# Multi-head cross-attention with RMS normalisation, rotary embedding and residual add

A Trainium2 kernel in raw Bass, and a series of changes to it. Each change is traced through the code, then its result is given.

The setup block walks one static list, `order`, on every engine: SP loads context tiles and weights, PE transposes them through three PSUM banks, and ACT and DVE split each transpose into a high and a low float16 part. The same list produces the scaled value rows and the rotated keys, which go to DRAM, and the factors in `scales` that later undo the gains. The attention block then runs 128 units, one per batch and group of four heads, as a software pipeline in which a slot at step `s` works on several units at different lags. Static slots surround a hardware loop, and the PSUM banks `a_ps`, `b_ps`, `o_ps` and `score_ps` are reused within slots and from slot to slot. Explicit semaphore counts order all engines, most waits naming a tile, turn or unit number.

## The inputs

The reference program's inputs, by name, type and shape:

~~~text
x: float32 [32, 512, 512]
ctx_1024: float32 [32, 77, 512]
L0_xattn_norm_w: float32 [512]
L0_xattn_Wq: float32 [512, 512]
L0_xattn_Wkv: float32 [1024, 512]
L0_xattn_Wo: float32 [512, 512]
~~~

## The kernel

This version passes the check below. Parts that the changes do not touch are left out, as marked.

~~~python
from contextlib import ExitStack
import concourse.bass as bass
from concourse import mybir
F32 = mybir.dt.float32
F16 = mybir.dt.float16
ALU = mybir.AluOpType
ACT = mybir.ActivationFunctionType
AX = mybir.AxisListType
ABSMAX = bass.bass_isa.ReduceOp.absmax
P = 128
B, T, D = 32, 512, 512
S = 77
H, HD = 16, 32
KT = D // P
TT = T // P
G = H * HD // P
J = P // HD
UNITS = B * G
NTOK = B * S
CT = (NTOK + P - 1) // P
KCHUNK = (T // S) * S
EPS = 1e-6
TINY = 1e-30
W_TOP = 64.0
H_GAIN = 64.0
Q_TOP = 0.125
Q_GAIN = Q_TOP / (W_TOP * H_GAIN)
K_TOP = 8.0
O_TOP = 256.0
STACK = 3 * HD + 2
FIRST, LAST = -3, B + 2
LOOP_FROM, LOOP_TO = 4, B - 4
LO_V = 1
SWAP = [(d + HD // 2) % HD for d in range(HD)]
C_ID, C_COSQ, C_SINQ = 0, P, P + T
C_COSK, C_SINK = P + 2 * T, P + 2 * T + S
C_END = P + 2 * T + 2 * S
# ... lines 38 to 54 left out
def wait_from_first(eng, sem, value):
    if not isinstance(value, int) or value > 0:
        eng.wait_ge(sem, value)
class Slot:
    def __init__(self, pair, parity, g, steady):
        self.pair, self.parity, self.g, self.steady = pair, parity, g, steady
        self.i = 2 * pair + parity
        self.s = 4 * self.i + g
    def has(self, lag):
        return self.steady or 0 <= self.s - lag < UNITS
    def batch_ok(self, ahead):
        return self.steady or 0 <= self.i + ahead < B
    def unit(self, lag):
        ahead, g = divmod(self.g - lag, G)
        return self.i + ahead, self.pair + (self.parity + ahead) // 2, (self.parity + ahead) % 2, g
    def batch(self, ahead):
        return self.i + ahead, self.pair + (self.parity + ahead) // 2, (self.parity + ahead) % 2
class Input:
    def __init__(self, nc, ctx, x, ident):
        sb = lambda name, shape, dt=F32: ctx.enter_context(nc.sbuf_tensor(name, shape, dt))
        sem = lambda name: ctx.enter_context(nc.semaphore(name))
# ... lines 76 to 94 left out
    def square(self, act, t):
        b, half, par, j = t.unit(-9)
        if j == 0:
            act.wait_ge(self.x_got[par], 16 * (half + 1))
        wait_from_first(act, self.squared, t.s + 9)
        wait_from_first(act, self.rstd_b, t.s + 6)
        self.nc.scalar.activation(self.junk[:, :], self.x_in[:, par, j, :], ACT.Square, scale=D ** -0.5 / H_GAIN,
                                  accum_out=self.sumsq[:, j:j + 1]).then_inc(self.squared, 1)
    def root(self, pool, t):
        b, half, par, j = t.unit(-9)
        pool.wait_ge(self.squared, t.s + 10)
        self.nc.gpsimd.tensor_tensor(self.mean_eps[:, j:j + 1], self.sumsq[:, j:j + 1], self.scaled_eps[:, :],
                                     ALU.add).then_inc(self.rstd_a, 1)
        pool.wait_ge(self.rstd_a, t.s + 10)
        wait_from_first(pool, self.normed, t.s + 6)
        self.nc.gpsimd.tensor_tensor(self.rstd[:, j:j + 1], self.mean_eps[:, j:j + 1], self.minus_half[:, :],
                                     ALU.pow).then_inc(self.rstd_b, 1)
    def normalise(self, act, t):
        b, half, par, j = t.unit(-8)
        act.wait_ge(self.rstd_b, t.s + 9)
        if j == 0:
            wait_from_first(act, self.turned, 4 * (b - 2) + 4)
        self.nc.scalar.activation(self.x_norm[:, par, j, :], self.x_in[:, par, j, :], ACT.Copy,
                                  scale=self.rstd[:, j:j + 1]).then_inc(self.normed, 1)
    def turn(self, pe, t, bank):
        b, half, par = t.batch(1)
        for j in range(TT):
            mm = self.nc.tensor.transpose(bank[:, j * P:(j + 1) * P],
                                          self.x_norm[:, par, j, t.g * P:(t.g + 1) * P], self.ident)
        mm.then_inc(self.turned, 1)
    def high(self, act, t, bank):
        b, half, par = t.batch(1)
        act.wait_ge(self.turned, t.s + 5)
        self.nc.scalar.activation(self.h_t[:, par, 0, t.g, :], bank[:, :], ACT.Copy).then_inc(self.h_hi, 1)
    def low(self, dve, t, bank):
        b, half, par = t.batch(1)
        dve.wait_ge(self.h_hi, t.s + 5)
        self.nc.vector.tensor_tensor(self.h_t[:, par, 1, t.g, :], bank[:, :], self.h_t[:, par, 0, t.g, :],
                                     ALU.subtract).then_inc(self.h_lo, 1)
def setup_block(nc, sb_keep, inp, x_ctx, norm_w, w_q, w_kv, w_o, consts_in, k_hi_dram, k_lo_dram, v_dram):
    consts, wq, wo, scales = sb_keep
    ident = consts[:, C_ID:C_ID + P]
    V, K, Q, O = range(4)
    mats = [w_kv[D:2 * D, :], w_kv[0:D, :], w_q, w_o]
    chunks = [(c, min(KCHUNK, NTOK - c)) for c in range(0, NTOK, KCHUNK)]
    k_items = [(q, m) for q in range(len(chunks)) for m in range(G)]
    NK = len(k_items)
    fill = [Slot(i // 2, i % 2, g, False) for i in range(FIRST, 0) for g in range(G)]
    LATE = 8
    CRING, NRING = 5, 3
    BANKS, DIAGS = 3, 4
    def tokens(t):
        return min(P, NTOK - t * P)
    order = [("square", 0), ("norm", 0), ("gain", V), ("turn", "c", 0, 0), ("square", 1), ("norm", 1), ("turn", "c", 1, 0)]
    order += [("turn", "w", V, k) for k in range(KT)] + [("square", 2), ("norm", 2), ("square", 3), ("gain", K)]
    beside = {t: [("turn", "w", K, t)] for t in range(KT)}
    for n in range(2 * KT):
        beside.setdefault(1 + n, []).append(("w_square", *divmod(n, KT)))
    for q, (c, cols) in enumerate(chunks):
        beside.setdefault(min((c + cols + P - 1) // P, CT - 1), []).append(("table", q))
    for t in range(CT):
        if t + 4 < CT:
            order.append(("square", t + 4))
        if t + 3 < CT:
            order.append(("norm", t + 3))
        if t < CT - LATE:
            order.append(("value", t))
        if t + 2 < CT:
            order.append(("turn", "c", t + 2, 0))
        order.append(("spread", t))
        order += beside.get(t, [])
    order.append(("scales",))
    late = {1: [("gain", Q)], 8: [("gain", O), ("undo",)]}
    for m, first in ((Q, 3), (O, 10)):
        for k in range(KT):
            late.setdefault(first + k, []).append(("turn", "w", m, k))
    for n in range(LATE):
        late.setdefault(NK - 1 - 3 * (LATE - 1 - n), []).append(("value", CT - LATE + n))
    for n in range(NK):
        order.append(("key", n))
        order += [("fill", fill[f]) for f in range(n * len(fill) // (NK - G), (n + 1) * len(fill) // (NK - G)) if f < len(fill)]
        order += late.get(n, [])
    turns = [step for step in order if step[0] == "turn"]
    number = {step: z for z, step in enumerate(turns)}
    with ExitStack() as ctx:
        sb = lambda name, shape, dt=F32: ctx.enter_context(nc.sbuf_tensor(name, shape, dt))
        sem = lambda name: ctx.enter_context(nc.semaphore(name))
        ps = lambda name, shape: ctx.enter_context(nc.psum_tensor(name, shape, F32))
        w_nat = sb("w_nat", [P, 2, KT, D])
        kv_t = sb("kv_t", [P, 2, 2, KT, D], F16)
        w_col = sb("w_col", [P, KT])
        q_col = sb("q_col", [P, KT])
        c_nat = sb("c_nat", [P, CRING, D])
        c_norm = sb("c_norm", [P, NRING, D])
        c_t = sb("c_t", [P, 2, KT, NTOK], F16)
        c_mean = sb("c_mean", [P, CT])
        c_floor = sb("c_floor", [P, CT])
        c_scale = sb("c_scale", [P, CT])
        c_size = sb("c_size", [P, CT])
        c_diag = sb("c_diag", [P, DIAGS, P])
# ... lines 195 to 258 left out
        def size(n):
            return chunks[k_items[n][0]][1]
        def key_sum(eng, do, n):
            eng.wait_ge(k_read, n + 1)
            eng.wait_ge(k_sin, n + 1)
            if n >= 2:
                eng.wait_ge(k_lo, n - 1)
            if n >= 1:
                eng.wait_ge(k_full, n)
            do.tensor_tensor(k_rot[:, n % 2, 0:size(n)], cos_part[:, n % 2, 0:size(n)],
                             sin_part[:, n % 2, 0:size(n)], ALU.add).then_inc(k_full, 1)
        @block.sync
        def _(sp):
            def load_w(m):
                if m >= 2:
                    sp.wait_ge(turned, number["turn", "w", m - 2, KT - 1] + 1)
                    sp.wait_ge(w_squared, 2 * KT)
                    sp.wait_ge(gained, m - 1)
                sp.dma_start(w_nat[:, m % 2, :, :], mats[m].rearrange("(t p) d -> p t d", p=P)).then_inc(w_in[m % 2], 16)
            def load_c(t):
                n = tokens(t)
                if t >= CRING:
                    sp.wait_ge(c_normed, t - CRING + 1)
                sp.dma_start(c_nat[0:n, t % CRING, :], x_ctx[t * P:t * P + n, :]).then_inc(c_in[t % CRING], 16)
            load_c(0)
            sp.dma_start(consts[:, C_ID:C_ID + P], consts_in[:, C_ID:C_ID + P]).then_inc(ident_in, 16)
# ... lines 285 to 287 left out
            load_w(K)
            sp.dma_start(w_col[:, :], norm_w.rearrange("(k p) -> p k", p=P), allow_slow_non_contiguous=True).then_inc(col_in, 16)
            for t in range(4, CT):
                load_c(t)
                if t == CRING:
                    sp.dma_start(consts[:, P:C_END], consts_in[:, P:C_END]).then_inc(const_in, 16)
            for b, m in enumerate((Q, O)):
                sp.dma_start(inp.x_in[:, b, :, :], inp.x_load[b]).then_inc(inp.x_got[b], 16)
                load_w(m)
            def store_keys(n):
                q, m = k_items[n]
                c, cols = chunks[q]
                rows = slice(m * P, (m + 1) * P)
                sp.wait_ge(k_hi, n + 1)
                sp.dma_start(k_hi_dram[rows, c:c + cols], k_part[:, n % 2, 0, 0:cols]).then_inc(k_out[n % 2], 16)
                sp.wait_ge(k_lo, n + 1)
                sp.dma_start(k_lo_dram[rows, c:c + cols], k_part[:, n % 2, 1, 0:cols]).then_inc(k_out[n % 2], 16)
            for step in order:
                if step[0] == "key" and step[1] >= 2:
                    store_keys(step[1] - 2)
                elif step[0] == "fill" and step[1].i == -1 and step[1].g == 0:
                    sp.wait_ge(inp.normed, TT)
                    sp.dma_start(inp.x_in[:, 0, :, :], inp.x_load[2]).then_inc(inp.x_got[0], 16)
            store_keys(NK - 2)
            store_keys(NK - 1)
            for n in range(2):
                sp.wait_ge(k_out[n], 32 * ((NK + 1 - n) // 2))
                sp.wait_ge(v_out[n], 16 * ((CT + 1 - n) // 2))
        @block.tensor
        def _(pe):
            pe.wait_ge(ident_in, 16)
            pe.wait_ge(set_ready, 6)
            for step in order:
                if step[0] == "turn":
                    z = number[step]
                    if z >= BANKS:
                        pe.wait_ge(lo_done, z - BANKS + 1)
                    _, what, m, k = step
                    if what == "w":
# ... lines 327 to 329 left out
                                                     w_nat[:, m % 2, t, k * P:(k + 1) * P], ident)
                    else:
                        t, n = m, tokens(m)
                        pe.wait_ge(c_normed, t + 1)
                        for k in range(KT):
                            mm = nc.tensor.transpose(tp[:, z % BANKS, k * P:k * P + n],
                                                     c_norm[0:n, t % NRING, k * P:(k + 1) * P], ident[0:n, 0:n])
                    mm.then_inc(turned, 1)
                elif step[0] == "spread":
                    t, n = step[1], tokens(step[1])
                    pe.wait_ge(c_diagonal, t + 1)
                    wait_from_first(pe, n_copied, t)
                    nc.tensor.matmul(hp[:, 0:n], ones[0:n, :], c_diag[0:n, t % DIAGS, 0:n],
                                     start=True, stop=True).then_inc(n_spread, 1)
                elif step[0] == "value":
                    t, rows = step[1], tokens(step[1])
                    last = max(number["turn", "c", t, 0], number["turn", "w", V, KT - 1])
                    pe.wait_ge(lo_done, last + 1)
                    if t >= 2:
                        pe.wait_ge(v_copied, t - 1)
                    for k in range(KT):
                        for h, w in ((0, 0), (0, 1), (1, 0)):
                            mm = nc.tensor.matmul(vp[0:rows, t % 2, :], c_t[:, h, k, t * P:t * P + rows],
                                                  kv_t[:, V, w, k, :], start=(k == 0 and h == 0 and w == 0),
                                                  stop=(k == KT - 1 and h == 1))
                    mm.then_inc(v_done, 1)
                elif step[0] == "key":
                    n = step[1]
                    q, m = k_items[n]
                    c, cols = chunks[q]
                    if n == 0:
                        pe.wait_ge(lo_done, number["turn", "c", CT - 1, 0] + 1)
                    if n >= 2:
                        pe.wait_ge(k_read, n - 1)
                    for k in range(KT):
                        for w, h in ((0, 0), (0, 1), (1, 0)):
                            mm = nc.tensor.matmul(kp[:, n % 2, 0:cols], kv_t[:, K, w, k, m * P:(m + 1) * P],
                                                  c_t[:, h, k, c:c + cols], start=(k == 0 and h == 0 and w == 0),
                                                  stop=(k == KT - 1 and w == 1))
                    mm.then_inc(k_done, 1)
                elif step[0] == "fill" and step[1].batch_ok(1):
                    t = step[1]
                    if t.g == 0:
                        pe.wait_ge(inp.normed, TT)
                        pe.wait_ge(n_copied, CT)
                    wait_from_first(pe, inp.h_lo, t.s + 4)
                    inp.turn(pe, t, hp)
        def item(step):
            z = number[step]
            _, what, m, k = step
            src = tp[:, z % BANKS, :]
            if what == "c":
                n = tokens(m)
                src = src.rearrange("p (k n) -> p k n", k=KT)[:, :, 0:n]
                return src, [c_t[:, part, :, m * P:m * P + n] for part in range(2)], None
            dst = [(kv_t[:, m, part, k, :] if m in (V, K) else (wq, wo)[m - Q][:, part, k, :]) for part in range(2)]
            return src, dst, (q_col[:, k:k + 1] if m == Q else gain[:, m:m + 1])
        @block.scalar
        def _(act):
            taken = []
            def square(sem, rows, src, dst, scale):
                if taken:
                    act.wait_ge(taken[-1], taken.count(taken[-1]))
                nc.scalar.activation(s_junk[0:rows, :], src, ACT.Square, scale=scale, accum_out=dst).then_inc(sem, 1)
                taken.append(sem)
            def key_high(n):
                act.wait_ge(scaled, 1)
                act.wait_ge(k_full, n + 1)
                if n >= 2:
                    act.wait_ge(k_out[n % 2], 32 * (n // 2))
                nc.scalar.activation(k_part[:, n % 2, 0, 0:size(n)], k_rot[:, n % 2, 0:size(n)], ACT.Copy,
                                     scale=k_gain[:, :]).then_inc(k_hi, 1)
            act.wait_ge(set_ready, 6)
            for step in order:
                if step[0] == "square":
                    t, n = step[1], tokens(step[1])
                    act.wait_ge(c_in[t % CRING], 16 * (t // CRING + 1))
                    square(c_squared, n, c_nat[0:n, t % CRING, :], c_mean[0:n, t:t + 1], D ** -0.5 / H_GAIN)
                elif step[0] == "turn":
                    src, dst, scale = item(step)
                    act.wait_ge(turned, number[step] + 1)
                    if step[1] == "w":
                        act.wait_ge(gained, step[2] + 1)
                    nc.scalar.activation(dst[0], src, ACT.Copy, scale=1.0 if scale is None else scale).then_inc(hi_done, 1)
                elif step[0] == "w_square":
                    _, m, t = step
# ... lines 416 to 421 left out
                elif step[0] == "value":
# ... lines 423 to 425 left out
                    if t >= 2:
                        act.wait_ge(v_out[t % 2], 16 * (t // 2))
                    nc.scalar.activation(v_row[0:rows, t % 2, :], vp[0:rows, t % 2, :], ACT.Copy,
                                         scale=c_size[0:rows, t:t + 1]).then_inc(v_copied, 1)
                    act.wait_ge(v_copied, t + 1)
                    act.dma_start(v_dram[t * P:t * P + rows, :], v_row[0:rows, t % 2, :]).then_inc(v_out[t % 2], 16)
                elif step[0] == "key" and step[1] >= 1:
                    key_high(step[1] - 1)
# ... lines 434 to 486 left out
        def _(dve):
            done = [0]
            def link(instruction):
                done[0] += 1
                instruction.then_inc(step_done, 1)
                dve.wait_ge(step_done, done[0])
            def key_low(n):
                dve.wait_ge(k_hi, n + 1)
                nc.vector.scalar_tensor_tensor(out=k_part[:, n % 2, 1, 0:size(n)], in0=k_rot[:, n % 2, 0:size(n)],
                                               scalar=k_gain[:, :], in1=k_part[:, n % 2, 0, 0:size(n)],
                                               op0=ALU.mult, op1=ALU.subtract).then_inc(k_lo, 1)
            nc.vector.memset(ones[:, :], 1.0).then_inc(set_ready, 1)
            dve.wait_ge(ident_in, 16)
            for step in order:
                if step[0] == "turn":
                    src, dst, scale = item(step)
                    dve.wait_ge(hi_done, number[step] + 1)
                    if scale is None:
                        nc.vector.tensor_tensor(dst[1], src, dst[0], ALU.subtract).then_inc(lo_done, 1)
                    else:
                        nc.vector.scalar_tensor_tensor(out=dst[1], in0=src, scalar=scale, in1=dst[0],
                                                       op0=ALU.mult, op1=ALU.subtract).then_inc(lo_done, 1)
                elif step[0] == "gain":
                    m = step[1]
# ... lines 511 to 523 left out
                        link(last)
                        last = nc.vector.tensor_scalar(q_col[:, :], w_col[:, :], gain[:, m:m + 1], None, ALU.mult)
                    last.then_inc(gained, 1)
                elif step[0] == "norm":
                    t, n = step[1], tokens(step[1])
                    dve.wait_ge(c_rooted, t + 1)
                    if t >= NRING:
                        dve.wait_ge(turned, number["turn", "c", t - NRING, 0] + 1)
                    nc.vector.tensor_scalar(c_norm[0:n, t % NRING, :], c_nat[0:n, t % CRING, :], c_scale[0:n, t:t + 1], None,
                                            ALU.mult).then_inc(c_normed, 1)
                    nc.vector.reciprocal(c_size[0:n, t:t + 1], c_scale[0:n, t:t + 1]).then_inc(c_sized, 1)
                    dve.wait_ge(c_sized, t + 1)
                    if t >= DIAGS:
                        dve.wait_ge(n_spread, t - DIAGS + 1)
                    nc.vector.tensor_scalar(c_diag[0:n, t % DIAGS, :], ident[0:n, :], c_size[0:n, t:t + 1], None,
                                            ALU.mult).then_inc(c_diagonal, 1)
                elif step[0] == "table":
                    q = step[1]
# ... lines 542 to 545 left out
                    cos_k, sin_k = (consts[:, col:col + S].unsqueeze(1).to_broadcast([P, cols // S, S])
                                    for col in (C_COSK, C_SINK))
                    nc.vector.tensor_tensor(sin_chunk, n_chunk, sin_k, ALU.mult).then_inc(sined, 1)
                    dve.wait_ge(sined, q + 1)
                    nc.vector.tensor_tensor(n_chunk, n_chunk, cos_k, ALU.mult).then_inc(tabled, 1)
                elif step[0] == "scales":
                    dve.wait_ge(w_squared, 2 * KT)
                    for m in (V, K):
                        nc.vector.tensor_reduce(tops[:, 5 + m:6 + m], w_square[:, m * KT:(m + 1) * KT],
                                                AX.X, ALU.max).then_inc(row_top_in, 1)
                    dve.wait_ge(c_floored, CT)
                    nc.vector.tensor_reduce(tops[:, 7:8], c_floor[:, :], AX.X, ALU.max).then_inc(row_top_in, 1)
                    dve.wait_ge(row_top_out, 1)
                    nc.vector.tensor_scalar(bound2[:, :], top_all[:, 5:7], top_all[:, 7:8], TINY,
                                            ALU.mult, ALU.max).then_inc(bounded2, 1)
                    dve.wait_ge(rooted, 1)
                    link(nc.vector.scalar_tensor_tensor(out=bound[:, :], in0=root[:, :], scalar=D * H_GAIN, in1=gain[:, 0:2],
                                                        op0=ALU.mult, op1=ALU.mult))
                    link(nc.vector.reciprocal(bound_inv[:, :], bound[:, :]))
                    nc.vector.tensor_scalar(scales[:, 1:2], bound_inv[:, V:V + 1], O_TOP, None, ALU.mult)
                    nc.vector.tensor_scalar(k_gain[:, :], bound_inv[:, K:K + 1], K_TOP, None, ALU.mult).then_inc(scaled, 1)
                elif step[0] == "undo":
                    nc.vector.tensor_scalar(product[:, 0:1], w_top[:, Q:Q + 1], w_top[:, K:K + 1],
                                            HD ** -0.5 / (Q_TOP * K_TOP * W_TOP), ALU.mult, ALU.mult)
                    link(nc.vector.tensor_scalar(product[:, 1:2], w_top[:, O:O + 1], w_top[:, V:V + 1],
                                                 1.0 / (W_TOP * W_TOP * O_TOP), ALU.mult, ALU.mult))
                    nc.vector.tensor_tensor(scales[:, 0:1], product[:, 0:1], bound[:, K:K + 1], ALU.mult)
                    nc.vector.tensor_tensor(scales[:, 2:3], product[:, 1:2], bound[:, V:V + 1], ALU.mult)
                elif step[0] == "key":
                    n = step[1]
                    q, m = k_items[n]
                    c, cols = chunks[q]
                    dve.wait_ge(tabled, q + 1)
                    dve.wait_ge(k_done, n + 1)
# ... lines 580 to 594 left out
def attention_block(nc, sb_keep, inp, x, out, k_hi_dram, k_lo_dram, v_dram):
# ... lines 596 to 606 left out
    READY = 3
    with ExitStack() as ctx:
        sb = lambda name, shape, dt=F32: ctx.enter_context(nc.sbuf_tensor(name, shape, dt))
        ps = lambda name, shape: ctx.enter_context(nc.psum_tensor(name, shape, F32))
        sem = lambda name: ctx.enter_context(nc.semaphore(name))
# ... lines 612 to 631 left out
        score_ps = ps("score_ps", [P, J, T])
        o_ps = ps("o_ps", [P, 2, D])
        a_ps = ps("a_ps", [P, T])
        b_ps = ps("b_ps", [P, T])
        ident16 = sb("ident16", [P, P], F16)
        SPARE = 4
        def turn_bank(t):
            return o_ps[:, 0, :] if not t.steady and t.s < SPARE else a_ps[:, :]
        def max_bank(t, lag):
            return (o_ps[:, 1, :] if not t.steady and t.s - lag < SPARE else a_ps[:, :]).bitcast(F16)
        o_heads = o_ps[:, :, 0:TT * J // 2 * (HD + 1)].rearrange("p b (n c) -> p b n c", c=HD + 1)
        sp_passed = sem("sp_passed")
        zeroed = sem("zeroed")
        ready = sem("ready")
        res_got = [sem(f"res_got{n}") for n in range(TT)]
        stored = [sem(f"stored{n}") for n in range(TT)]
# ... lines 648 to 661 left out
        def run(eng, body):
            for i in range(LOOP_FROM):
                for g in range(G):
                    body(Slot(i // 2, i % 2, g, False))
            with eng.Fori(LOOP_FROM // 2, LOOP_TO // 2) as pair:
                for parity in range(2):
                    for g in range(G):
                        body(Slot(pair, parity, g, True))
            for i in range(LOOP_TO, LAST + 1):
                for g in range(G):
                    body(Slot(i // 2, i % 2, g, False))
# ... lines 673 to 675 left out
            def load_diagonal(b, par):
                for j in range(J):
                    sp.dma_start(k_diag[j * HD:(j + 1) * HD, par, :, j * S:(j + 1) * S],
                                 k_hi_groups[b, j]).then_inc(diag_got[par], 16)
            load_diagonal(0, 0)
            def settle(t):
                if t.steady:
                    sp.sem_inc(sp_passed, 1)
# ... lines 684 to 736 left out
        def _(pe):
            def slot(t):
                i, s, g = t.i, t.s, t.g
                if t.has(4):
# ... lines 741 to 743 left out
                    if h == 0:
                        pe.wait_ge(k_got[par], 16 * 3 * (half + 1))
                    pe.wait_ge(max_red, s - 1 if t.steady else min(s - 1, UNITS))
                    if not t.steady:
                        wait_from_first(pe, exped, s - 4)
                    for j in range(J):
                        mm = nc.tensor.matmul(score_ps[0:S, j, :], k_stack[:, par, J * h + j, :], q_stack[:, h, j, :],
                                              start=True, stop=True)
                    mm.then_inc(scored, 1)
                if t.has(0):
                    if g == 0:
                        pe.wait_ge(h_lo, 4 * i + 4)
                    if t.steady or s > SPARE:
                        wait_from_first(pe, max_rows, s - 1)
                    else:
                        wait_from_first(pe, q_read, s)
                    if not t.steady and s > SPARE:
                        wait_from_first(pe, h_lo, min(s + 4, UNITS))
                    for k in range(KT):
                        for w, h in ((0, 0), (0, 1), (1, 0)):
                            mm = nc.tensor.matmul(a_ps[:, :], wq[:, w, k, g * P:(g + 1) * P], h_t[:, t.parity, h, k, :],
                                                  start=(k == 0 and w == 0 and h == 0), stop=(k == KT - 1 and w == 1))
                    mm.then_inc(q_done, 1)
                if t.has(6):
                    pe.wait_ge(o_full, s - 5)
                    wait_from_first(pe, added, s - 10)
                    for q in range(TT):
                        mm = nc.tensor.transpose(b_ps[:, q * P:(q + 1) * P], o_norm[:, q, :], ident)
                    mm.then_inc(o_turned, 1)
                if t.has(1):
                    b, half, par, h = t.unit(1)
                    pe.wait_ge(q_hi, s)
# ... lines 776 to 782 left out
                    for q in range(TT):
                        mm = nc.tensor.matmul(score_ps[:, q, 0:J * S], q_part[:, h, 0, q * P:(q + 1) * P],
                                              k_diag[:, par, h, :], start=True, stop=True)
                    mm.then_inc(max_mm, 1)
                if t.has(5):
                    b, half, par, h = t.unit(5)
# ... lines 789 to 793 left out
                    if not t.steady:
                        wait_from_first(pe, o_full, s - 5)
                    for q in range(TT):
                        for j in range(J):
# ... lines 798 to 803 left out
                            mm = nc.tensor.matmul(cell, lo, v_part[:, par, head, 0:HD + 1], start=False, stop=True)
                    mm.then_inc(valued, 1)
                if t.batch_ok(1):
                    b, half, par = t.batch(1)
# ... lines 808 to 812 left out
                        wait_from_first(pe, h_lo, s + 4)
                    inp.turn(pe, t, turn_bank(t))
                if t.has(10):
                    b, half, par, j = t.unit(10)
                    if j == 0:
                        pe.wait_ge(o_lo, 4 * b + 4)
                    if t.has(6):
                        pe.wait_ge(o_lo, s - 5)
                    else:
                        wait_from_first(pe, added, s - 10)
                    for k in range(KT):
                        for o, w in ((0, 0), (0, 1), (1, 0)):
                            mm = nc.tensor.matmul(b_ps[:, :], o_part[:, par, o, k, j * P:(j + 1) * P], wo[:, w, k, :],
                                                  start=(k == 0 and o == 0 and w == 0), stop=(k == KT - 1 and o == 1))
                    mm.then_inc(projected, 1)
                if t.has(1):
                    pe.wait_ge(max_lo, s)
                    if t.batch_ok(1) and (t.steady or s >= SPARE):
                        pe.wait_ge(h_lo, s + 5)
                    elif t.has(0) and s >= SPARE:
                        pe.wait_ge(q_read, s + 1)
                    if not t.steady:
                        wait_from_first(pe, max_rows, s - 1)
                    for q in range(TT):
                        mm = nc.tensor.transpose(max_bank(t, 0)[0:2 * J, q * P:(q + 1) * P], max_part[:, q, :], ident16[:, :])
                    mm.then_inc(max_t, 1)
            run(pe, slot)
        @block.scalar
        def _(act):
            def slot(t):
                i, s, g = t.i, t.s, t.g
                if t.has(2):
                    act.wait_ge(max_t, s - 1)
                    wait_from_first(act, max_stacked[g], 32 * i)
                    nc.scalar.activation(max_row[:, g % 2, :], max_bank(t, 1)[0:2 * J, 0:T], ACT.Copy).then_inc(max_rows, 1)
                if t.has(1):
                    b, half, par, h = t.unit(1)
# ... lines 850 to 860 left out
                if t.has(6):
                    b, half, par, h = t.unit(6)
                    act.wait_ge(o_turned, s - 5)
                    wait_from_first(act, projected, 4 * (b - 2) + 4)
                    nc.scalar.activation(o_part[:, par, 0, h, :], b_ps[:, :], ACT.Copy).then_inc(o_hi, 1)
                if t.has(4):
# ... lines 867 to 881 left out
        def _(pool):
            nc.gpsimd.memset(k_stack[3 * HD:STACK, :, :, :], -1.0).then_inc(ready, 1)
            nc.gpsimd.memset(v_part[:, :, :, HD:HD + 1], 1.0).then_inc(ready, 1)
            pool.wait_ge(ready, READY)
            def slot(t):
# ... lines 887 to 894 left out
                if t.has(0):
                    pool.wait_ge(q_read, s + 1)
                    wait_from_first(pool, q_full, s)
                    nc.gpsimd.tensor_tensor(sin_part[:, :], swapped[:, :], sin_q, ALU.mult).then_inc(q_sin, 1)
                if t.has(4):
                    pool.wait_ge(p_hi, s - 3)
# ... lines 901 to 904 left out
        def _(dve):
            nc.vector.memset(k_diag[:, :, :, :], 0.0).then_inc(zeroed, 1)
            nc.vector.tensor_copy(ident16[:, :], ident).then_inc(ready, 1)
            def slot(t):
                i, s, g = t.i, t.s, t.g
                if t.has(1):
                    dve.wait_ge(q_sin, s)
                    dve.wait_ge(q_read, s)
                    wait_from_first(dve, q_lo, s - 1)
                    nc.vector.tensor_tensor(q_rot[:, :], cos_part[:, :], sin_part[:, :], ALU.add).then_inc(q_full, 1)
                if t.has(11):
                    b, half, par, j = t.unit(11)
                    dve.wait_ge(projected, s - 10)
                    dve.wait_ge(res_got[j], 16 * (b + 1))
                    nc.vector.scalar_tensor_tensor(out=res[:, j, :], in0=b_ps[:, :], scalar=out_scale, in1=res[:, j, :],
                                                   op0=ALU.mult, op1=ALU.add).then_inc(added, 1)
                if t.has(6):
                    dve.wait_ge(valued, s - 5)
                    wait_from_first(dve, o_full, s - 6)
                    nc.vector.reciprocal(recip[:, :].rearrange("p (b n) -> p b n", b=2),
                                         o_heads[:, :, :, HD]).then_inc(recip_done, 1)
                    dve.wait_ge(recip_done, s - 5)
                    wait_from_first(dve, o_turned, s - 6)
                    nc.vector.tensor_tensor(
                        o_norm[:, :, :].rearrange("p (b q) (j c) -> p b (q j) c", b=2, c=HD), o_heads[:, :, :, 0:HD],
                        recip[:, :].rearrange("p (b n) -> p b n", b=2).unsqueeze(3).to_broadcast([P, 2, TT * J // 2, HD]),
                        ALU.mult).then_inc(o_full, 1)
                if t.has(5):
                    u = (g + 1) % 2
                    dve.wait_ge(p_hi, s - 4)
                    nc.vector.tensor_tensor(p_part[:, u, 1, 0:LO_V, :], probs[:, u, 0:LO_V, :], p_part[:, u, 0, 0:LO_V, :],
                                            ALU.subtract).then_inc(p_lo_v, 1)
                if t.has(0):
# ... lines 938 to 940 left out
                    nc.vector.tensor_tensor(cos_part[:, :], a_ps[:, :], cos_q, ALU.mult)
                    nc.vector.stream_shuffle(swapped[:, :], a_ps[:, :], SWAP).then_inc(q_read, 1)
                if t.has(6):
                    b, half, par, h = t.unit(6)
                    dve.wait_ge(o_hi, s - 5)
                    nc.vector.tensor_tensor(o_part[:, par, 1, h, :], b_ps[:, :], o_part[:, par, 0, h, :],
                                            ALU.subtract).then_inc(o_lo, 1)
                if t.has(1):
                    dve.wait_ge(max_mm, s)
# ... lines 950 to 958 left out
                if g == 2 and t.batch_ok(0):
                    b, half, par = t.batch(0)
                    dve.wait_ge(v_hi, b + 1)
                    nc.vector.scalar_tensor_tensor(
                        out=v_part[:, par, :, HD + 1:2 * HD + 1], in0=v_sb[:, par, :].rearrange("s (h d) -> s h d", d=HD),
                        scalar=v_gain[0:S, :], in1=v_part[:, par, :, 0:HD], op0=ALU.mult, op1=ALU.subtract).then_inc(v_lo, 1)
                if t.batch_ok(1):
                    inp.low(dve, t, turn_bank(t))
            run(dve, slot)
def cross_attention(nc, x, ctx_in, norm_w, w_q, w_kv, w_o, consts_in, out):
    with ExitStack() as ctx:
        sb = lambda name, shape, dt: ctx.enter_context(nc.sbuf_tensor(name, shape, dt))
        k_hi_dram = nc.dram_tensor("k_hi_dram", [D, NTOK], F16, kind="Internal").ap()
        k_lo_dram = nc.dram_tensor("k_lo_dram", [D, NTOK], F16, kind="Internal").ap()
        v_dram = nc.dram_tensor("v_dram", [NTOK, D], F32, kind="Internal").ap()
# ... lines 974 to 983 left out
def kernel(x, ctx_1024, L0_xattn_norm_w, L0_xattn_Wq, L0_xattn_Wkv, L0_xattn_Wo):
# ... lines 985 to 994 left out
    aps = [nc.dram_tensor(name, a.shape, mybir.dt.from_np(a.dtype), kind="ExternalInput").ap()
           for name, a in arrays.items()]
    out = nc.dram_tensor("out", (B, T, D), F32, kind="ExternalOutput").ap()
# ... lines 998 to 1000 left out
~~~

## The check

Each version is built for the chip and then run in the instruction-level simulator with its race detector on. The run must end, and the outputs must be finite and agree with the reference within bounds. A version can fail by a data race (a PSUM bank conflict among them), a semaphore race, a deadlock, NaN or inf, wrong values, a read of memory that it has not written, or a refusal by the build. The simulator fills memory that was never written with NaN and refuses most reads of bytes that still belong to an earlier tile.

## Change 1, to the kernel above

~~~diff
--- before.py
+++ after.py
@@ -140,40 +140,37 @@
     k_items = [(q, m) for q in range(len(chunks)) for m in range(G)]
     NK = len(k_items)
     fill = [Slot(i // 2, i % 2, g, False) for i in range(FIRST, 0) for g in range(G)]
-    LATE = 8
-    CRING, NRING = 5, 3
+    CRING = 6
     BANKS, DIAGS = 3, 4
     def tokens(t):
         return min(P, NTOK - t * P)
     order = [("square", 0), ("norm", 0), ("gain", V), ("turn", "c", 0, 0), ("square", 1), ("norm", 1), ("turn", "c", 1, 0)]
-    order += [("turn", "w", V, k) for k in range(KT)] + [("square", 2), ("norm", 2), ("square", 3), ("gain", K)]
+    order += [("turn", "w", V, k) for k in range(KT)] + [("square", 2), ("gain", K)]
     beside = {t: [("turn", "w", K, t)] for t in range(KT)}
     for n in range(2 * KT):
         beside.setdefault(1 + n, []).append(("w_square", *divmod(n, KT)))
+    beside.setdefault(CT - 7, []).append(("gain", Q))
+    for k in range(KT):
+        beside.setdefault(CT - 6 + k, []).append(("turn", "w", Q, k))
+    beside.setdefault(CT - 4, []).append(("gain", O))
+    for k in range(KT):
+        beside.setdefault(CT - 2 + k // 2, []).append(("turn", "w", O, k))
     for q, (c, cols) in enumerate(chunks):
         beside.setdefault(min((c + cols + P - 1) // P, CT - 1), []).append(("table", q))
     for t in range(CT):
-        if t + 4 < CT:
-            order.append(("square", t + 4))
         if t + 3 < CT:
-            order.append(("norm", t + 3))
-        if t < CT - LATE:
-            order.append(("value", t))
+            order.append(("square", t + 3))
+        if t + 2 < CT:
+            order.append(("norm", t + 2))
+        order.append(("value", t))
         if t + 2 < CT:
             order.append(("turn", "c", t + 2, 0))
         order.append(("spread", t))
         order += beside.get(t, [])
     order.append(("scales",))
-    late = {1: [("gain", Q)], 8: [("gain", O), ("undo",)]}
-    for m, first in ((Q, 3), (O, 10)):
-        for k in range(KT):
-            late.setdefault(first + k, []).append(("turn", "w", m, k))
-    for n in range(LATE):
-        late.setdefault(NK - 1 - 3 * (LATE - 1 - n), []).append(("value", CT - LATE + n))
     for n in range(NK):
         order.append(("key", n))
         order += [("fill", fill[f]) for f in range(n * len(fill) // (NK - G), (n + 1) * len(fill) // (NK - G)) if f < len(fill)]
-        order += late.get(n, [])
     turns = [step for step in order if step[0] == "turn"]
     number = {step: z for z, step in enumerate(turns)}
     with ExitStack() as ctx:
@@ -185,7 +182,7 @@
         w_col = sb("w_col", [P, KT])
         q_col = sb("q_col", [P, KT])
         c_nat = sb("c_nat", [P, CRING, D])
-        c_norm = sb("c_norm", [P, NRING, D])
+        c_norm = sb("c_norm", [P, 2, D])
         c_t = sb("c_t", [P, 2, KT, NTOK], F16)
         c_mean = sb("c_mean", [P, CT])
         c_floor = sb("c_floor", [P, CT])
@@ -291,9 +288,10 @@
                 load_c(t)
                 if t == CRING:
                     sp.dma_start(consts[:, P:C_END], consts_in[:, P:C_END]).then_inc(const_in, 16)
-            for b, m in enumerate((Q, O)):
+                if t in (CT - 6, CT - 3):
+                    load_w({CT - 6: Q, CT - 3: O}[t])
+            for b in range(2):
                 sp.dma_start(inp.x_in[:, b, :, :], inp.x_load[b]).then_inc(inp.x_got[b], 16)
-                load_w(m)
             def store_keys(n):
                 q, m = k_items[n]
                 c, cols = chunks[q]
@@ -333,7 +331,7 @@
                         pe.wait_ge(c_normed, t + 1)
                         for k in range(KT):
                             mm = nc.tensor.transpose(tp[:, z % BANKS, k * P:k * P + n],
-                                                     c_norm[0:n, t % NRING, k * P:(k + 1) * P], ident[0:n, 0:n])
+                                                     c_norm[0:n, t % 2, k * P:(k + 1) * P], ident[0:n, 0:n])
                     mm.then_inc(turned, 1)
                 elif step[0] == "spread":
                     t, n = step[1], tokens(step[1])
@@ -358,7 +356,7 @@
                     q, m = k_items[n]
                     c, cols = chunks[q]
                     if n == 0:
-                        pe.wait_ge(lo_done, number["turn", "c", CT - 1, 0] + 1)
+                        pe.wait_ge(lo_done, len(turns))
                     if n >= 2:
                         pe.wait_ge(k_read, n - 1)
                     for k in range(KT):
@@ -527,9 +525,9 @@
                 elif step[0] == "norm":
                     t, n = step[1], tokens(step[1])
                     dve.wait_ge(c_rooted, t + 1)
-                    if t >= NRING:
-                        dve.wait_ge(turned, number["turn", "c", t - NRING, 0] + 1)
-                    nc.vector.tensor_scalar(c_norm[0:n, t % NRING, :], c_nat[0:n, t % CRING, :], c_scale[0:n, t:t + 1], None,
+                    if t >= 2:
+                        dve.wait_ge(turned, number["turn", "c", t - 2, 0] + 1)
+                    nc.vector.tensor_scalar(c_norm[0:n, t % 2, :], c_nat[0:n, t % CRING, :], c_scale[0:n, t:t + 1], None,
                                             ALU.mult).then_inc(c_normed, 1)
                     nc.vector.reciprocal(c_size[0:n, t:t + 1], c_scale[0:n, t:t + 1]).then_inc(c_sized, 1)
                     dve.wait_ge(c_sized, t + 1)
~~~

The change prepares the Q and O weights and all value tiles inside the context loop, drops the `late` schedule, and resizes the rings to six `c_nat` and two `c_norm` slots. Two things are to be checked: whether every column of `scales` that is read later is written by a step in `order`, and whether `load_w` for Q and O can issue among the `load_c` calls without a circular wait.

The `scales` step writes `scales[:, 1:2]`. Columns 0 and 2 are written under `elif step[0] == "undo":`, which DVE enters only for a step of that name. The step `("undo",)` stood in `late`, at key 8. The diff deletes `late` and `order += late.get(n, [])`, and the new `beside` entries bring back only `gain` and `turn` for Q and O. The branch therefore runs zero times. `scales` belongs to `sb_keep`, which `attention_block` also receives; column 0 undoes the Q and K gains, column 2 the O and V gains, and the DVE op that raises `added` scales by `out_scale`. The attention block reads columns of `scales` that were never written.

The loads close without a circle. `load_w(Q)` follows `load_c(14)` and needs `w_squared` at 8, made in passes 1 to 8, where ACT needs tiles up to 11. `load_w(O)` follows `load_c(17)` and needs the K turns of passes 0 to 3 and `gained` at 2. `gain` runs for Q in pass 13 and for O in pass 16. The unwritten columns decide.

Verdict: it reads memory that it has not written, or goes out of bounds.

Result: the version read memory that it had not written, or went out of bounds.

~~~text
RuntimeError: Attempt to read data for sbuf tensor scales (id: 9) accessed memory that's uninitialized
~~~

## Change 2, to the kernel above

~~~diff
--- before.py
+++ after.py
@@ -141,22 +141,22 @@
     NK = len(k_items)
     fill = [Slot(i // 2, i % 2, g, False) for i in range(FIRST, 0) for g in range(G)]
     LATE = 8
-    CRING, NRING = 5, 3
+    CRING = 6
     BANKS, DIAGS = 3, 4
     def tokens(t):
         return min(P, NTOK - t * P)
     order = [("square", 0), ("norm", 0), ("gain", V), ("turn", "c", 0, 0), ("square", 1), ("norm", 1), ("turn", "c", 1, 0)]
-    order += [("turn", "w", V, k) for k in range(KT)] + [("square", 2), ("norm", 2), ("square", 3), ("gain", K)]
+    order += [("turn", "w", V, k) for k in range(KT)] + [("square", 2), ("gain", K)]
     beside = {t: [("turn", "w", K, t)] for t in range(KT)}
     for n in range(2 * KT):
         beside.setdefault(1 + n, []).append(("w_square", *divmod(n, KT)))
     for q, (c, cols) in enumerate(chunks):
         beside.setdefault(min((c + cols + P - 1) // P, CT - 1), []).append(("table", q))
     for t in range(CT):
-        if t + 4 < CT:
-            order.append(("square", t + 4))
         if t + 3 < CT:
-            order.append(("norm", t + 3))
+            order.append(("square", t + 3))
+        if t + 2 < CT:
+            order.append(("norm", t + 2))
         if t < CT - LATE:
             order.append(("value", t))
         if t + 2 < CT:
@@ -185,7 +185,7 @@
         w_col = sb("w_col", [P, KT])
         q_col = sb("q_col", [P, KT])
         c_nat = sb("c_nat", [P, CRING, D])
-        c_norm = sb("c_norm", [P, NRING, D])
+        c_norm = sb("c_norm", [P, 2, D])
         c_t = sb("c_t", [P, 2, KT, NTOK], F16)
         c_mean = sb("c_mean", [P, CT])
         c_floor = sb("c_floor", [P, CT])
@@ -333,7 +333,7 @@
                         pe.wait_ge(c_normed, t + 1)
                         for k in range(KT):
                             mm = nc.tensor.transpose(tp[:, z % BANKS, k * P:k * P + n],
-                                                     c_norm[0:n, t % NRING, k * P:(k + 1) * P], ident[0:n, 0:n])
+                                                     c_norm[0:n, t % 2, k * P:(k + 1) * P], ident[0:n, 0:n])
                     mm.then_inc(turned, 1)
                 elif step[0] == "spread":
                     t, n = step[1], tokens(step[1])
@@ -527,9 +527,9 @@
                 elif step[0] == "norm":
                     t, n = step[1], tokens(step[1])
                     dve.wait_ge(c_rooted, t + 1)
-                    if t >= NRING:
-                        dve.wait_ge(turned, number["turn", "c", t - NRING, 0] + 1)
-                    nc.vector.tensor_scalar(c_norm[0:n, t % NRING, :], c_nat[0:n, t % CRING, :], c_scale[0:n, t:t + 1], None,
+                    if t >= 2:
+                        dve.wait_ge(turned, number["turn", "c", t - 2, 0] + 1)
+                    nc.vector.tensor_scalar(c_norm[0:n, t % 2, :], c_nat[0:n, t % CRING, :], c_scale[0:n, t:t + 1], None,
                                             ALU.mult).then_inc(c_normed, 1)
                     nc.vector.reciprocal(c_size[0:n, t:t + 1], c_scale[0:n, t:t + 1]).then_inc(c_sized, 1)
                     dve.wait_ge(c_sized, t + 1)
~~~

The change enlarges the `c_nat` ring from five slots to six, shrinks `c_norm` from three to two, and runs `square` and `norm` one tile later in `order`. Two things are to be checked: whether each `norm` waits on a `turned` count that PE reaches without needing that `norm`, and whether every `c_nat` slot is fully read before `load_c` refills it.

In loop pass `t` DVE runs norm `t + 2`, which waits until `turned` has passed the turn of context tile `t`. That turn stands in pass `t - 2`, or in the opening part for tiles 0 and 1. DVE's own step for it, behind `hi_done`, which ACT raises only after `turned`, lies earlier in DVE's program. PE waits at that turn for norm `t` and the `lo_done` of three turns before, and the steps ahead of it on PE use earlier tiles or the V and K weights. The Trainium skill, page "TensorE: Matmul & The Clock Gate", states that matmuls end in program order, so one increment covers all four transposes out of the `c_norm` slot.

A `c_nat` slot is read by `square` and by `norm`. From `t` = 6 on, `load_c(t)` waits for `c_normed` at `t - 5`, the count that norm `t - 6` makes; that norm waits for `c_rooted` and uses the `c_scale` derived from its square. Square `t` stands in pass `t - 3` and norm `t - 6` in pass `t - 8`, five passes earlier, or in the opening part for `t` of 6 and 7, so the refill comes after both reads and never waits on its own consumer.

Verdict: it passes the check.

Result: the version passed the check.

## Change 3, on top of change 2

~~~diff
--- before.py
+++ after.py
@@ -140,7 +140,6 @@
     k_items = [(q, m) for q in range(len(chunks)) for m in range(G)]
     NK = len(k_items)
     fill = [Slot(i // 2, i % 2, g, False) for i in range(FIRST, 0) for g in range(G)]
-    LATE = 8
     CRING = 6
     BANKS, DIAGS = 3, 4
     def tokens(t):
@@ -150,6 +149,12 @@
     beside = {t: [("turn", "w", K, t)] for t in range(KT)}
     for n in range(2 * KT):
         beside.setdefault(1 + n, []).append(("w_square", *divmod(n, KT)))
+    beside.setdefault(CT - 7, []).append(("gain", Q))
+    for k in range(KT):
+        beside.setdefault(CT - 6 + k, []).append(("turn", "w", Q, k))
+    beside.setdefault(CT - 4, []).append(("gain", O))
+    for k in range(KT):
+        beside.setdefault(CT - 2 + k // 2, []).append(("turn", "w", O, k))
     for q, (c, cols) in enumerate(chunks):
         beside.setdefault(min((c + cols + P - 1) // P, CT - 1), []).append(("table", q))
     for t in range(CT):
@@ -157,23 +162,15 @@
             order.append(("square", t + 3))
         if t + 2 < CT:
             order.append(("norm", t + 2))
-        if t < CT - LATE:
-            order.append(("value", t))
+        order.append(("value", t))
         if t + 2 < CT:
             order.append(("turn", "c", t + 2, 0))
         order.append(("spread", t))
         order += beside.get(t, [])
     order.append(("scales",))
-    late = {1: [("gain", Q)], 8: [("gain", O), ("undo",)]}
-    for m, first in ((Q, 3), (O, 10)):
-        for k in range(KT):
-            late.setdefault(first + k, []).append(("turn", "w", m, k))
-    for n in range(LATE):
-        late.setdefault(NK - 1 - 3 * (LATE - 1 - n), []).append(("value", CT - LATE + n))
     for n in range(NK):
         order.append(("key", n))
         order += [("fill", fill[f]) for f in range(n * len(fill) // (NK - G), (n + 1) * len(fill) // (NK - G)) if f < len(fill)]
-        order += late.get(n, [])
     turns = [step for step in order if step[0] == "turn"]
     number = {step: z for z, step in enumerate(turns)}
     with ExitStack() as ctx:
@@ -291,9 +288,10 @@
                 load_c(t)
                 if t == CRING:
                     sp.dma_start(consts[:, P:C_END], consts_in[:, P:C_END]).then_inc(const_in, 16)
-            for b, m in enumerate((Q, O)):
+                if t in (CT - 6, CT - 3):
+                    load_w({CT - 6: Q, CT - 3: O}[t])
+            for b in range(2):
                 sp.dma_start(inp.x_in[:, b, :, :], inp.x_load[b]).then_inc(inp.x_got[b], 16)
-                load_w(m)
             def store_keys(n):
                 q, m = k_items[n]
                 c, cols = chunks[q]
@@ -358,7 +356,7 @@
                     q, m = k_items[n]
                     c, cols = chunks[q]
                     if n == 0:
-                        pe.wait_ge(lo_done, number["turn", "c", CT - 1, 0] + 1)
+                        pe.wait_ge(lo_done, len(turns))
                     if n >= 2:
                         pe.wait_ge(k_read, n - 1)
                     for k in range(KT):
@@ -563,14 +561,13 @@
                                                         op0=ALU.mult, op1=ALU.mult))
                     link(nc.vector.reciprocal(bound_inv[:, :], bound[:, :]))
                     nc.vector.tensor_scalar(scales[:, 1:2], bound_inv[:, V:V + 1], O_TOP, None, ALU.mult)
-                    nc.vector.tensor_scalar(k_gain[:, :], bound_inv[:, K:K + 1], K_TOP, None, ALU.mult).then_inc(scaled, 1)
-                elif step[0] == "undo":
+                    nc.vector.tensor_scalar(k_gain[:, :], bound_inv[:, K:K + 1], K_TOP, None, ALU.mult)
                     nc.vector.tensor_scalar(product[:, 0:1], w_top[:, Q:Q + 1], w_top[:, K:K + 1],
                                             HD ** -0.5 / (Q_TOP * K_TOP * W_TOP), ALU.mult, ALU.mult)
                     link(nc.vector.tensor_scalar(product[:, 1:2], w_top[:, O:O + 1], w_top[:, V:V + 1],
                                                  1.0 / (W_TOP * W_TOP * O_TOP), ALU.mult, ALU.mult))
                     nc.vector.tensor_tensor(scales[:, 0:1], product[:, 0:1], bound[:, K:K + 1], ALU.mult)
-                    nc.vector.tensor_tensor(scales[:, 2:3], product[:, 1:2], bound[:, V:V + 1], ALU.mult)
+                    nc.vector.tensor_tensor(scales[:, 2:3], product[:, 1:2], bound[:, V:V + 1], ALU.mult).then_inc(scaled, 1)
                 elif step[0] == "key":
                     n = step[1]
                     q, m = k_items[n]
~~~

The change moves Q and O weight preparation and all value steps into the context loop, folds `undo` into `scales`, and signals `scaled` on the last `scales` write. Two things are to be checked: whether `w_top` for Q and O is written before the `scales` step reads it, and whether `load_w` reuses a `w_nat` slot only after its earlier matrix is consumed, without a circular wait.

`("gain", Q)` now stands in pass `CT - 7` = 13 and `("gain", O)` in pass 16, while `scales` is appended after pass 19. DVE walks `order` in sequence. In the version it starts from, `undo` stood directly behind `("gain", O)`; the merged reads of `w_top` still come after all four gains.

`load_w(Q)` refills `w_nat` slot 0, used for V, and waits for `turned` at 6, `w_squared` at 8 and `gained` at 1. `load_w(O)` refills slot 1, used for K, with `turned` at 14 and `gained` at 2. These counts arise in the opening part and in passes 0 to 8, where ACT needs tiles up to 11, and the loads stand behind `load_c(14)` and `load_c(17)`. Neither waits on a step that needs it.

`scaled` moves to the last `scales` write. Three DVE ops stand between the `k_gain` write and that increment, and `link` waits for the second of them; the Trainium skill, page "VectorE: DVE Perf Modes", reports that on the engine itself one intervening op already removes the stale read. PE's first key waits for `len(turns)`, 20 + 16 = 36, and all 36 turns precede it.

Verdict: it passes the check.

Result: the version passed the check.

## Change 4, on top of change 2

~~~diff
--- before.py
+++ after.py
@@ -141,7 +141,7 @@
     NK = len(k_items)
     fill = [Slot(i // 2, i % 2, g, False) for i in range(FIRST, 0) for g in range(G)]
     LATE = 8
-    CRING = 6
+    CRING, NRING = 5, 3
     BANKS, DIAGS = 3, 4
     def tokens(t):
         return min(P, NTOK - t * P)
~~~

The change sets `CRING` to 5 and defines `NRING` as 3, while the `c_norm` allocation and its indexing stay at two slots. Two things are to be checked: whether five `c_nat` slots suffice for the `load_c` waits on `c_normed` under the present `order`, and whether every use of `c_norm` and its `turned` wait agrees on the same slot count.

With five slots, `load_c(t)` waits from `t` = 5 on for `c_normed` at `t - 4`, which norm `t - 5` makes after its own square. Norm `t - 5` stands in pass `t - 7`, or in the opening part for `t` of 5 and 6, and square `t`, the first reader of the new tile, in pass `t - 3`. Nothing that norm `t - 5` needs is queued on SP behind `load_c(t)`: its own tile was loaded earlier, `load_w(K)` stands before `load_c(4)` and has no wait, and the Q and O weights are first used after key 1. The table constants now follow `load_c(5)`, which needs only norm 0; the first `table` step is in pass 4. ACT waits on `c_in[t % CRING]` for `16 * (t // CRING + 1)`, so count and slot use the same five.

`c_norm` is allocated as `[P, 2, D]`. DVE writes `t % 2`, PE reads `t % 2`, and norm `t` waits from `t` = 2 on for the turn of tile `t - 2`, the previous user of that slot. `NRING` = 3 enters none of these lines, so the three agree on two slots.

Verdict: it passes the check.

Result: the version passed the check.

## Change 5, to the kernel above

~~~diff
--- before.py
+++ after.py
@@ -635,10 +635,17 @@
         b_ps = ps("b_ps", [P, T])
         ident16 = sb("ident16", [P, P], F16)
         SPARE = 4
+        PROJECT = 10
         def turn_bank(t):
             return o_ps[:, 0, :] if not t.steady and t.s < SPARE else a_ps[:, :]
+        def projection_bank(t, lag):
+            if t.steady or t.s - lag <= UNITS:
+                return b_ps
+            return a_ps if t.s - lag < UNITS + 6 or (t.s - lag) % 2 else b_ps
         def max_bank(t, lag):
-            return (o_ps[:, 1, :] if not t.steady and t.s - lag < SPARE else a_ps[:, :]).bitcast(F16)
+            if t.steady or t.s - lag >= PROJECT:
+                return a_ps[:, :].bitcast(F16)
+            return (o_ps[:, 1, :] if t.s - lag < SPARE else b_ps[:, :]).bitcast(F16)
         o_heads = o_ps[:, :, 0:TT * J // 2 * (HD + 1)].rearrange("p b (n c) -> p b n c", c=HD + 1)
         sp_passed = sem("sp_passed")
         zeroed = sem("zeroed")
@@ -753,7 +760,7 @@
                 if t.has(0):
                     if g == 0:
                         pe.wait_ge(h_lo, 4 * i + 4)
-                    if t.steady or s > SPARE:
+                    if t.steady or s > PROJECT:
                         wait_from_first(pe, max_rows, s - 1)
                     else:
                         wait_from_first(pe, q_read, s)
@@ -766,7 +773,12 @@
                     mm.then_inc(q_done, 1)
                 if t.has(6):
                     pe.wait_ge(o_full, s - 5)
-                    wait_from_first(pe, added, s - 10)
+                    if t.steady or s <= UNITS + 1:
+                        wait_from_first(pe, added, s - 10)
+                        if not t.steady and s <= PROJECT:
+                            pe.wait_ge(max_rows, s - 1)
+                    else:
+                        pe.wait_ge(o_lo, s - 6)
                     for q in range(TT):
                         mm = nc.tensor.transpose(b_ps[:, q * P:(q + 1) * P], o_norm[:, q, :], ident)
                     mm.then_inc(o_turned, 1)
@@ -827,7 +839,10 @@
                     mm.then_inc(projected, 1)
                 if t.has(1):
                     pe.wait_ge(max_lo, s)
-                    if t.batch_ok(1) and (t.steady or s >= SPARE):
+                    if not t.steady and SPARE <= s < PROJECT:
+                        if t.has(6):
+                            pe.wait_ge(o_lo, s - 5)
+                    elif t.batch_ok(1) and (t.steady or s >= SPARE):
                         pe.wait_ge(h_lo, s + 5)
                     elif t.has(0) and s >= SPARE:
                         pe.wait_ge(q_read, s + 1)
@@ -912,23 +927,27 @@
                     dve.wait_ge(q_read, s)
                     wait_from_first(dve, q_lo, s - 1)
                     nc.vector.tensor_tensor(q_rot[:, :], cos_part[:, :], sin_part[:, :], ALU.add).then_inc(q_full, 1)
-                if t.has(11):
-                    b, half, par, j = t.unit(11)
-                    dve.wait_ge(projected, s - 10)
-                    dve.wait_ge(res_got[j], 16 * (b + 1))
-                    nc.vector.scalar_tensor_tensor(out=res[:, j, :], in0=b_ps[:, :], scalar=out_scale, in1=res[:, j, :],
-                                                   op0=ALU.mult, op1=ALU.add).then_inc(added, 1)
-                if t.has(6):
-                    dve.wait_ge(valued, s - 5)
-                    wait_from_first(dve, o_full, s - 6)
-                    nc.vector.reciprocal(recip[:, :].rearrange("p (b n) -> p b n", b=2),
-                                         o_heads[:, :, :, HD]).then_inc(recip_done, 1)
-                    dve.wait_ge(recip_done, s - 5)
-                    wait_from_first(dve, o_turned, s - 6)
-                    nc.vector.tensor_tensor(
-                        o_norm[:, :, :].rearrange("p (b q) (j c) -> p b (q j) c", b=2, c=HD), o_heads[:, :, :, 0:HD],
-                        recip[:, :].rearrange("p (b n) -> p b n", b=2).unsqueeze(3).to_broadcast([P, 2, TT * J // 2, HD]),
-                        ALU.mult).then_inc(o_full, 1)
+                def output():
+                    if t.has(11):
+                        b, half, par, j = t.unit(11)
+                        dve.wait_ge(projected, s - 10)
+                        dve.wait_ge(res_got[j], 16 * (b + 1))
+                        nc.vector.scalar_tensor_tensor(out=res[:, j, :], in0=projection_bank(t, 1)[:, :], scalar=out_scale, in1=res[:, j, :],
+                                                       op0=ALU.mult, op1=ALU.add).then_inc(added, 1)
+                def divide():
+                    if t.has(6):
+                        dve.wait_ge(valued, s - 5)
+                        wait_from_first(dve, o_full, s - 6)
+                        nc.vector.reciprocal(recip[:, :].rearrange("p (b n) -> p b n", b=2),
+                                             o_heads[:, :, :, HD]).then_inc(recip_done, 1)
+                        dve.wait_ge(recip_done, s - 5)
+                        wait_from_first(dve, o_turned, s - 6)
+                        nc.vector.tensor_tensor(
+                            o_norm[:, :, :].rearrange("p (b q) (j c) -> p b (q j) c", b=2, c=HD), o_heads[:, :, :, 0:HD],
+                            recip[:, :].rearrange("p (b n) -> p b n", b=2).unsqueeze(3).to_broadcast([P, 2, TT * J // 2, HD]),
+                            ALU.mult).then_inc(o_full, 1)
+                for stage in (output, divide) if t.steady or s <= UNITS + 1 else (divide, output):
+                    stage()
                 if t.has(5):
                     u = (g + 1) % 2
                     dve.wait_ge(p_hi, s - 4)
~~~

The change adds `projection_bank`, places some early `max_bank` tiles in `b_ps`, alters several PE waits, and reorders `output` and `divide` in the last slots. Two things are to be checked: whether `output` reads the bank that the PE projection wrote for that unit, and whether the early maxima in `b_ps` are kept apart from the `o_norm` transposes and their readers.

PE's projection still ends in `nc.tensor.matmul(b_ps[:, :], o_part[...], ...)` for every unit. DVE's `output` now reads `projection_bank(t, 1)`, which leaves `b_ps` once `t.s - 1` exceeds `UNITS` = 128. For `s` = 130 to 134 it returns `a_ps`, and afterwards it returns `a_ps` for every even `s`. `output` serves unit `s - 11`, so units 119 to 123, 125 and 127 take `a_ps`. The last writes there are the Q product of slot 127 and the maxima transposed in slot 128. `projected` is met, yet the value read is no projection. The result is finite and wrong in `res` for batches 29 to 31. For slots 130 to 133 PE also drops the wait on `added`, so the `o_norm` transposes overwrite unread projections in `b_ps`.

The early maxima are kept apart. Slots 4 to 9 write them to `b_ps` after `o_lo` at `s - 5` where `has(6)` holds. Through slot 10 the `o_norm` transposes wait for `max_rows` at `s - 1`, ACT's read of all earlier maxima.

Verdict: it gives wrong values.

Result: the version gave wrong values.

~~~text
output 0 (32, 512, 512): relative error 1.323e+00 (under 2e-2 is asked for); farthest at (31, 419, 188): -30.912389755249023 for 1.6820685863494873
~~~

## Change 6, on top of change 2

~~~diff
--- before.py
+++ after.py
@@ -563,8 +563,7 @@
                                                         op0=ALU.mult, op1=ALU.mult))
                     link(nc.vector.reciprocal(bound_inv[:, :], bound[:, :]))
                     nc.vector.tensor_scalar(scales[:, 1:2], bound_inv[:, V:V + 1], O_TOP, None, ALU.mult)
-                    nc.vector.tensor_scalar(k_gain[:, :], bound_inv[:, K:K + 1], K_TOP, None, ALU.mult).then_inc(scaled, 1)
-                elif step[0] == "undo":
+                    nc.vector.tensor_scalar(k_gain[:, :], bound_inv[:, K:K + 1], K_TOP, None, ALU.mult)
                     nc.vector.tensor_scalar(product[:, 0:1], w_top[:, Q:Q + 1], w_top[:, K:K + 1],
                                             HD ** -0.5 / (Q_TOP * K_TOP * W_TOP), ALU.mult, ALU.mult)
                     link(nc.vector.tensor_scalar(product[:, 1:2], w_top[:, O:O + 1], w_top[:, V:V + 1],
~~~

The change merges the `undo` arithmetic into the `scales` step, removes the `undo` branch, and takes the `scaled` increment off the `k_gain` write. Two things are to be checked: whether `w_top` for Q and O is already written when the `scales` step reads it, and whether `scaled` reaches the value that `key_high` waits for.

`order.append(("scales",))` stands after the context loop and before the first key. `late` still places `("gain", Q)` behind key 1 and `("gain", O)` behind key 8, with `("undo",)` directly after it, where both maxima existed. The arithmetic now runs under `scales`, and its first added instruction takes `w_top[:, Q:Q + 1]` as input. DVE walks `order` in sequence, so it reaches this read before its own `gain` step for Q, the step in which that matrix is taken up. At that point only the V and K gains have been run. The columns of `w_top` for Q and O hold nothing, and the read meets memory that was never written.

The second place fails too. The diff removes `.then_inc(scaled, 1)` from the `k_gain` write, and the last `scales` write carries no increment, so `scaled` stays at 0. `key_high(0)`, issued at key 1, waits for 1, and ACT would stop there for good. The unwritten `w_top` is met first, because DVE reads it in the step ahead of every key.

Verdict: it reads memory that it has not written, or goes out of bounds.

Result: the version read memory that it had not written, or went out of bounds.

~~~text
RuntimeError: Attempt to read data for sbuf tensor w_top (id: 46) accessed memory that's uninitialized
~~~

## Change 7, on top of change 2

~~~diff
--- before.py
+++ after.py
@@ -146,7 +146,7 @@
     def tokens(t):
         return min(P, NTOK - t * P)
     order = [("square", 0), ("norm", 0), ("gain", V), ("turn", "c", 0, 0), ("square", 1), ("norm", 1), ("turn", "c", 1, 0)]
-    order += [("turn", "w", V, k) for k in range(KT)] + [("square", 2), ("gain", K)]
+    order += [("turn", "w", V, k) for k in range(KT)] + [("square", 2), ("norm", 2), ("square", 3), ("gain", K)]
     beside = {t: [("turn", "w", K, t)] for t in range(KT)}
     for n in range(2 * KT):
         beside.setdefault(1 + n, []).append(("w_square", *divmod(n, KT)))
~~~

The change adds `("norm", 2)` and `("square", 3)` to the opening part of `order`, leaving the loop that follows as it is. Two things are to be checked: whether the counts on `c_squared` and `c_normed` still match the tile numbers their waits assume, and whether each `c_norm` slot is written only when PE has no pending read of it.

`order` now opens with squares 0 to 3 and norms 0 to 2. The loop still appends `("square", t + 3)` and `("norm", t + 2)` from `t` = 0, so square 3 and norm 2 each stand twice. The first square 3 brings `c_squared` to 4, the number that stands for tiles 0 to 3. The second writes `c_mean[0:n, 3:4]` again through `accum_out=dst`. It waits for `c_in[3]` and, through `taken`, for ACT's own four squares. Neither holds it behind the reader of that column, and a reader released at 4 is not held behind it: the two accesses of `c_mean` race. From tile 4 on, square `t - 1` already makes the count `t + 1`, so a column can be read before its only write.

`c_norm` breaks as well. On `turned` the repeated norm 2 waits only for the turn of tile 0 and rewrites slot 0, while PE's turn of tile 2 waits for `c_normed` at 3, which the first norm 2 made. In `order` the repeated square comes first, so `c_mean` is met first.

Verdict: it fails with a data race.

Result: the version failed with a data race.

~~~text
RaceCondition: Single-core race (core 0)
READ(c_mean) without proper synchronization with prior op WRITE(c_mean) which is Activation instruction #11, but this READ is only synchronized with Activation instructions through #10.
Prior Instruction I-1121 : ACT Activation wait:S[c_squared]>=4 out=[dt.float16@s_junk_set:[[512, 128], [1, 512]], dt.float32@c_mean_set+3:[[20, 128], [1, 1]]] in=[dt.float32@c_nat_set+1536:[[3072, 128], [1, 512]], 0, 0.0006905339660024879, 0] func=ActivationFunctionType.Square  update:S[c_squared]++1
Current Instruction I-1590 :  PL TensorTensor wait:S[c_squared]>=4 out=[dt.float32@c_floor_set+3:[[20, 128], [1, 1]]] in=[dt.float32@c_mean_set+3:[[20, 128], [1, 1]], dt.float32@tiny_set:[[1, 128], [1, 1]]] op=AluOpType.add  update:S[c_floored]++1
~~~
